# First version of a fused GroupNorm, gated 1x1 convolution, linear attention and top-2 mixture-of-experts kernel, with hand-placed semaphores on five engine streams and split float32r matmuls

A Trainium2 kernel in raw Bass, reviewed for correctness before it was run.

## The reference

~~~python
import numpy as np
import jax
import jax.numpy as jnp
def _softmax(x, axis=-1):
    return jax.nn.softmax(x, axis=axis)
def _gelu(x):
    return jax.nn.gelu(x, approximate=True)
def _silu(x):
    return jax.nn.silu(x)
def _sigmoid(x):
    return jax.nn.sigmoid(x)
def _layernorm(x, axis=-1, eps=1e-05):
    m = jnp.mean(x, axis=axis, keepdims=True)
    v = jnp.var(x, axis=axis, keepdims=True)
    return (x - m) / jnp.sqrt(v + eps)
def _scatter_add(tgt, idx, src, axis=0):
    return tgt.at[idx].add(src)
def _segment_sum(src, seg, n):
    return jax.ops.segment_sum(src, seg, n)
kernel_name = 'mk_conv_attn_hybrid_d2_conv_nchw256_r4_91917a'
def setup_inputs(seed: int=0):
    np.random.seed(seed)
    _w = jnp.asarray
    def _rec_inputs():
        import jax
        import jax.numpy as jnp
        _gk = jax.random.key(seed)
        x = 7.22e-05 + 1 * jax.random.normal(jax.random.fold_in(_gk, 1), (32, 64, 32, 32), jnp.float32)
        return x
    x = _rec_inputs()
    def _L0_conv_setup():
        import jax, jax.numpy as jnp
        import numpy as np
        B, C, H, W = (32, 64, 32, 32)
        IC, MC, OC = (16, 16, 64)
        key = jax.random.key(seed)
        k = jax.random.split(key, 7)
        s = 1.0 / np.sqrt(C)
        s2 = 1.0 / np.sqrt(IC * MC)
        return {'x': jax.random.normal(k[0], (B, C, H, W), dtype=jnp.float32), 'info_w': jax.random.uniform(k[1], (IC, C), jnp.float32, -s, s), 'info_b': jax.random.uniform(k[2], (IC,), jnp.float32, -s, s), 'mask_w': jax.random.uniform(k[3], (MC, C), jnp.float32, -s, s), 'mask_b': jax.random.uniform(k[4], (MC,), jnp.float32, -s, s), 'out_w': jax.random.uniform(k[5], (OC, IC * MC), jnp.float32, -s2, s2), 'out_b': jax.random.uniform(k[6], (OC,), jnp.float32, -s2, s2)}
    _L0_conv_all = _L0_conv_setup()
    _L0_conv_in = {k: v for k, v in _L0_conv_all.items() if k in ('info_w', 'info_b', 'mask_w', 'mask_b', 'out_w', 'out_b')}
    del _L0_conv_all
    def _L1_attn_setup():
        import jax, jax.numpy as jnp
        import numpy as np
        NHEAD = 8
        ATT_EPS = 1e-06
        LN_EPS = 1e-05
        def _layernorm(x, g, b):
            mu = jnp.mean(x, axis=-1, keepdims=True)
            var = jnp.mean(jnp.square(x - mu), axis=-1, keepdims=True)
            return (x - mu) * jax.lax.rsqrt(var + LN_EPS) * g + b
        key = jax.random.key(seed)
        ks = jax.random.split(key, 7)
        N, L, C = (4, 4096, 64)
        s = 1.0 / np.sqrt(C)
        return {'x': jax.random.normal(ks[0], (N, L, C), jnp.float32), 'Wq': jax.random.normal(ks[1], (C, C), jnp.float32) * s, 'Wk': jax.random.normal(ks[2], (C, C), jnp.float32) * s, 'Wv': jax.random.normal(ks[3], (C, C), jnp.float32) * s, 'Wm': jax.random.normal(ks[4], (C, C), jnp.float32) * s, 'W1': jax.random.normal(ks[5], (2 * C, 2 * C), jnp.float32) * (1.0 / np.sqrt(2 * C)), 'W2': jax.random.normal(ks[6], (2 * C, C), jnp.float32) * (1.0 / np.sqrt(2 * C)), 'g1': jnp.ones((C,), jnp.float32), 'b1': jnp.zeros((C,), jnp.float32), 'g2': jnp.ones((C,), jnp.float32), 'b2': jnp.zeros((C,), jnp.float32)}
    _L1_attn_all = _L1_attn_setup()
    _L1_attn_in = {k: v for k, v in _L1_attn_all.items() if k in ('Wq', 'Wk', 'Wv', 'Wm', 'W1', 'W2', 'g1', 'b1', 'g2', 'b2')}
    del _L1_attn_all
    def _L1_ffn_setup():
        import jax, jax.numpy as jnp
        import numpy as np
        B, T, D, H, E = (16, 1024, 64, 128, 8)
        key = jax.random.key(seed)
        ks = jax.random.split(key, 5)
        x = jax.random.normal(ks[0], (B, T, D), dtype=jnp.float32)
        gate_w = jax.random.normal(ks[1], (D, E), dtype=jnp.float32) * 0.02
        gate_b = jnp.zeros((E,), dtype=jnp.float32)
        W1 = jax.random.normal(ks[2], (E, D, H), dtype=jnp.float32) * 0.02
        b1 = jnp.zeros((E, H), dtype=jnp.float32)
        W2 = jax.random.normal(ks[3], (E, H, D), dtype=jnp.float32) * 0.02
        b2 = jnp.zeros((E, D), dtype=jnp.float32)
        return {'x': x, 'gate_w': gate_w, 'gate_b': gate_b, 'W1': W1, 'b1': b1, 'W2': W2, 'b2': b2}
    _L1_ffn_all = _L1_ffn_setup()
    _L1_ffn_in = {k: v for k, v in _L1_ffn_all.items() if k in ('gate_w', 'gate_b', 'W1', 'b1', 'W2', 'b2')}
    del _L1_ffn_all
    return {'x': x, 'L0_conv_info_w': _L0_conv_in['info_w'], 'L0_conv_info_b': _L0_conv_in['info_b'], 'L0_conv_mask_w': _L0_conv_in['mask_w'], 'L0_conv_mask_b': _L0_conv_in['mask_b'], 'L0_conv_out_w': _L0_conv_in['out_w'], 'L0_conv_out_b': _L0_conv_in['out_b'], 'L1_attn_Wq': _L1_attn_in['Wq'], 'L1_attn_Wk': _L1_attn_in['Wk'], 'L1_attn_Wv': _L1_attn_in['Wv'], 'L1_attn_Wm': _L1_attn_in['Wm'], 'L1_attn_W1': _L1_attn_in['W1'], 'L1_attn_W2': _L1_attn_in['W2'], 'L1_attn_g1': _L1_attn_in['g1'], 'L1_attn_b1': _L1_attn_in['b1'], 'L1_attn_g2': _L1_attn_in['g2'], 'L1_attn_b2': _L1_attn_in['b2'], 'L1_ffn_gate_w': _L1_ffn_in['gate_w'], 'L1_ffn_gate_b': _L1_ffn_in['gate_b'], 'L1_ffn_W1': _L1_ffn_in['W1'], 'L1_ffn_b1': _L1_ffn_in['b1'], 'L1_ffn_W2': _L1_ffn_in['W2'], 'L1_ffn_b2': _L1_ffn_in['b2']}
def reference(x, L0_conv_info_w, L0_conv_info_b, L0_conv_mask_w, L0_conv_mask_b, L0_conv_out_w, L0_conv_out_b, L1_attn_Wq, L1_attn_Wk, L1_attn_Wv, L1_attn_Wm, L1_attn_W1, L1_attn_W2, L1_attn_g1, L1_attn_b1, L1_attn_g2, L1_attn_b2, L1_ffn_gate_w, L1_ffn_gate_b, L1_ffn_W1, L1_ffn_b1, L1_ffn_W2, L1_ffn_b2):
    import jax
    import jax.numpy as jnp
    def _L0_conv_ref(x, info_w, info_b, mask_w, mask_b, out_w, out_b):
        import jax, jax.numpy as jnp
        import numpy as np
        B, C, H, W = (32, 64, 32, 32)
        IC, MC, OC = (16, 16, 64)
        info = jax.nn.relu(jnp.einsum('ic,bchw->bihw', info_w, x) + info_b[None, :, None, None])
        mask = jax.nn.sigmoid(jnp.einsum('mc,bchw->bmhw', mask_w, x) + mask_b[None, :, None, None])
        expanded = (mask[:, :, None, :, :] * info[:, None, :, :, :]).reshape(x.shape[0], MC * IC, x.shape[2], x.shape[3])
        out = jax.nn.relu(jnp.einsum('oe,behw->bohw', out_w, expanded) + out_b[None, :, None, None])
        return out
    def _L1_attn_ref(x, Wq, Wk, Wv, Wm, W1, W2, g1, b1, g2, b2):
        import jax, jax.numpy as jnp
        import numpy as np
        NHEAD = 8
        ATT_EPS = 1e-06
        LN_EPS = 1e-05
        def _layernorm(x, g, b):
            mu = jnp.mean(x, axis=-1, keepdims=True)
            var = jnp.mean(jnp.square(x - mu), axis=-1, keepdims=True)
            return (x - mu) * jax.lax.rsqrt(var + LN_EPS) * g + b
        N, L, C = x.shape
        H = NHEAD
        D = C // H
        q = (x @ Wq).reshape(N, L, H, D)
        k = (x @ Wk).reshape(N, L, H, D)
        v = (x @ Wv).reshape(N, L, H, D)
        Q = jax.nn.elu(q) + 1.0
        K = jax.nn.elu(k) + 1.0
        v = v / L
        KV = jnp.einsum('nshd,nshv->nhdv', K, v)
        Z = 1.0 / (jnp.einsum('nlhd,nhd->nlh', Q, K.sum(axis=1)) + ATT_EPS)
        msg = jnp.einsum('nlhd,nhdv,nlh->nlhv', Q, KV, Z) * L
        msg = msg.reshape(N, L, C) @ Wm
        msg = _layernorm(msg, g1, b1)
        h = jnp.concatenate([x, msg], axis=-1) @ W1
        h = jax.nn.relu(h) @ W2
        msg = _layernorm(h, g2, b2)
        return x + msg
    def _L1_ffn_ref(x, gate_w, gate_b, W1, b1, W2, b2):
        import jax, jax.numpy as jnp
        import numpy as np
        B, T, D, H, E = (16, 1024, 64, 128, 8)
        Bb, Tt, Dd = x.shape
        Ee = gate_w.shape[1]
        xf = x.reshape(-1, Dd)
        N = xf.shape[0]
        logits = xf @ gate_w + gate_b
        probs = jax.nn.softmax(logits, axis=-1)
        top2_vals, top2_idx = jax.lax.top_k(probs, 2)
        cw = jnp.zeros((N, Ee), dtype=xf.dtype).at[jnp.arange(N)[:, None], top2_idx].add(top2_vals)
        def step(acc, params):
            w1, bb1, w2, bb2, we = params
            h = jax.nn.gelu(xf @ w1 + bb1, approximate=False)
            y = h @ w2 + bb2
            return (acc + we[:, None] * y, None)
        out, _ = jax.lax.scan(step, jnp.zeros_like(xf), (W1, b1, W2, b2, cw.T))
        return out.reshape(Bb, Tt, Dd)
    def _gn(v, G=32, eps=1e-05):
        B_, C_, H_, W_ = v.shape
        g = v.reshape(B_, G, C_ // G, H_, W_)
        m = jnp.mean(g, axis=(2, 3, 4), keepdims=True)
        s = jnp.var(g, axis=(2, 3, 4), keepdims=True)
        return ((g - m) / jnp.sqrt(s + eps)).reshape(v.shape)
    def _ln_c(v, eps=1e-06):
        m = jnp.mean(v, axis=1, keepdims=True)
        s = jnp.var(v, axis=1, keepdims=True)
        return (v - m) / jnp.sqrt(s + eps)
    def _ln_t(v, eps=1e-05):
        m = jnp.mean(v, axis=-1, keepdims=True)
        s = jnp.var(v, axis=-1, keepdims=True)
        return (v - m) / jnp.sqrt(s + eps)
    def _to_tokens(v):
        B_, C_, H_, W_ = v.shape
        return v.reshape(B_, C_, H_ * W_).transpose(0, 2, 1)
    def _from_tokens(t, like):
        B_, C_, H_, W_ = like.shape
        return t.transpose(0, 2, 1).reshape(B_, C_, H_, W_)
    x = x + _L0_conv_ref(_gn(x), L0_conv_info_w, L0_conv_info_b, L0_conv_mask_w, L0_conv_mask_b, L0_conv_out_w, L0_conv_out_b)
    t = _to_tokens(x)
    t = t + _L1_attn_ref(_ln_t(t), L1_attn_Wq, L1_attn_Wk, L1_attn_Wv, L1_attn_Wm, L1_attn_W1, L1_attn_W2, L1_attn_g1, L1_attn_b1, L1_attn_g2, L1_attn_b2)
    t = t + _L1_ffn_ref(_ln_t(t), L1_ffn_gate_w, L1_ffn_gate_b, L1_ffn_W1, L1_ffn_b1, L1_ffn_W2, L1_ffn_b2)
    x = _from_tokens(t, x)
    return x
_drawn_inputs = setup_inputs
def setup_inputs(seed=0):
    import zlib
    import numpy as np
    out = dict(_drawn_inputs(seed))
    spreads = {'L1_attn_g1': (1.0, 0.2),
     'L1_attn_b1': (0.0, 0.1),
     'L1_attn_g2': (1.0, 0.2),
     'L1_attn_b2': (0.0, 0.1),
     'L1_ffn_gate_b': (0.0, 0.8),
     'L1_ffn_b1': (0.0, 0.8),
     'L1_ffn_b2': (0.0, 0.8)}
    factors = {'L0_conv_mask_w': 2.686, 'L1_ffn_gate_w': 6.185, 'L1_ffn_W1': 8.0, 'L1_ffn_W2': 8.0}
    for name, (base, spread) in spreads.items():
        noise = np.random.default_rng([zlib.crc32(name.encode()), seed]).standard_normal(out[name].shape)
        drawn = base * np.exp(spread * noise) if base else spread * noise
        out[name] = jnp.asarray(drawn.astype(out[name].dtype))
    for name, factor in factors.items():
        out[name] = (out[name] * factor).astype(out[name].dtype)
    return out
~~~

## The kernel

A first version; none has passed the check yet.

The kernel runs the whole block on chip. Two images share the 128 partitions as (image, channel), four such pairs go through each trip, and four trips cover the batch. Normalisation means and the replication of masks and router weights are expressed as matmuls against small constant matrices, with rsqrt and the attention reciprocal built from Ln and Exp. The router and the expert first layer keep fp32-like accuracy by splitting operands into a rounded float32r part and a residual. Every engine has its own loop, and per-stage counting semaphores order the reuse of four two-bank PSUM tensors and the shared `BIG` scratch.

~~~python
from contextlib import ExitStack
import numpy as np
import concourse.bass as bass
from concourse import mybir
F32 = mybir.dt.float32
F32R = mybir.dt.float32r
ALU = mybir.AluOpType
ACT = mybir.ActivationFunctionType
AX_X = mybir.AxisListType.X
P = 128
C = 64
IMGS = 32
T = 1024
PAIRS = IMGS // 2
G = 4
ITERS = PAIRS // G
CH = 512
NCH = T // CH
TB = T // P
IC = 16
E = 8
HD = 8
HID = 128
EP = E // 2
STEPS = 2 * EP
VW = P + 2
LN_EPS = 1e-5
ATT_EPS = 1e-6
LNS = 4
COLS = {}
_at = 0
for _name, _width in [
    ("wim", 64), ("ow", 2 * C), ("center", P), ("mean", P), ("wq", P), ("wk", P), ("wv", P),
    ("wm_t", P), ("w1", HID), ("w2_t", HID), ("headmask", P), ("pairavg", P), ("ident", P),
    ("fold", C), ("w2e", E * C), ("gw", E), ("gb", 2 * TB * E), ("rank", 2 * TB * E), ("cols", 32),
]:
    COLS[_name] = (_at, _width)
    _at += _width
NW = _at
B_IM, B_OUT, G1, B1, G2, B2, EPS, AEPS, B1E, B2E = 0, 1, 2, 3, 4, 5, 6, 7, 8, 16
NREP = 6
NSEL = 2 * EP
ROUTER = 16
def build(nc, x, wpack, w1e, reps, out):
    xd = x.rearrange("(n two) c t -> n (two c) t", two=2)
    od = out.rearrange("(n two) c t -> n (two c) t", two=2)
    with ExitStack() as ctx:
        def sb(name, shape, dt=F32):
            return ctx.enter_context(nc.sbuf_tensor(name, shape, dt))
        def sem(name):
            return ctx.enter_context(nc.semaphore(name))
        def sems(name):
            return [sem(f"{name}{g}") for g in range(G)]
        W = sb("W", [P, NW])
        X = sb("X", [P, G, T])
        XN = sb("XN", [P, G, T])
        T1 = sb("T1", [P, G, T])
        T2 = sb("T2", [P, G, T])
        BIG = sb("BIG", [P, G, 4, T])
        S = sb("S", [P, G, 2, T], F32R)
        CT = sb("CT", [P, 2, T], F32R)
        CHL = sb("CHL", [P, G, 2, P])
        KVM = sb("KVM", [P, G, 2, P])
        WMC = sb("WMC", [P, P])
        W2C = sb("W2C", [P, C])
        W1G = sb("W1G", [P, HID])
        BH = sb("BH", [P, 1])
        BT = sb("BT", [P, 1])
        WEH = sb("WEH", [P, E, HID], F32R)
        WEL = sb("WEL", [P, E, HID], F32R)
        GWH = sb("GWH", [P, E], F32R)
        GWL = sb("GWL", [P, E], F32R)
        REP = sb("REP", [P, NREP + NSEL, P], F32R)
        ST = sb("ST", [P, G, 32])
        R = [ctx.enter_context(nc.psum_tensor(f"R{g}", [P, T], F32)) for g in range(G)]
        def w(name, rows=slice(0, P)):
            a, n = COLS[name]
            return W[rows, a:a + n]
        def col(k, rows=slice(0, P)):
            a = COLS["cols"][0] + k
            return W[rows, a:a + 1]
        def half(c):
            return slice(c * CH, (c + 1) * CH)
        def img(k):
            return slice(k * C, (k + 1) * C)
        Q = [BIG[:, g, 0, :] for g in range(G)]
        K = [BIG[:, g, 1, :] for g in range(G)]
        V = [BIG[:, g, 2:4, :].rearrange("p a t -> p (a t)")[:, 0:TB * VW].rearrange("p (j c) -> p j c", c=VW)
             for g in range(G)]
        U = [[BIG[:, g, k, :] for k in range(2)] for g in range(G)]
        HA = [[BIG[:, g, 2 + k, :] for k in range(2)] for g in range(G)]
        H = [BIG[:, 0, k, :] for k in range(4)]
        ACC = [BIG[:, 1, k, :] for k in range(4)]
        TM = [BIG[:, 2, k, :] for k in range(2)]
        CW = [BIG[:, 3, k, :] for k in range(2)]
        w_in = sem("w_in")
        ct_zero = sem("ct_zero")
        prep_split = sem("prep_split")
        prep_pe = sem("prep_pe")
        prep_done = sem("prep_done")
        x_in = sems("x_in")
        gn_part = sem("gn_part")
        gn_stat = sem("gn_stat")
        gn_dev = sem("gn_dev")
        gn_avg = sem("gn_avg")
        gn_var = sem("gn_var")
        gn_rstd = sem("gn_rstd")
        gn_ln = sem("gn_ln")
        gn_done = sem("gn_done")
        im_ps = sem("im_ps")
        im_act = sem("im_act")
        hl_high = sem("hl_high")
        hl_done = sem("hl_done")
        rep_ps = sem("rep_ps")
        ir_done = sem("ir_done")
        prod_done = sem("prod_done")
        oc_ps = sem("oc_ps")
        oc_act = sem("oc_act")
        x1_done = sem("x1_done")
        ln_ps = sem("ln_ps")
        ln_sq = sem("ln_sq")
        ln_cp = sem("ln_cp")
        ln_var = sem("ln_var")
        ln_log = sem("ln_log")
        ln_rstd = sem("ln_rstd")
        ln_done = sem("ln_done")
        qk_ps = sem("qk_ps")
        qk_exp = sem("qk_exp")
        qk_min = sem("qk_min")
        qk_done = sem("qk_done")
        v_ps = sem("v_ps")
        v_done = sem("v_done")
        kv_ps = sem("kv_ps")
        kv_done = sem("kv_done")
        den_ps = sem("den_ps")
        den_log = sem("den_log")
        den_done = sem("den_done")
        num_ps = sem("num_ps")
        msg_done = sem("msg_done")
        u_in = sems("u_in")
        h_ps = sem("h_ps")
        h_done = sem("h_done")
        y2_done = sem("y2_done")
        x2_done = sem("x2_done")
        ln_mul = sem("ln_mul")
        sp_high = sem("sp_high")
        s_in = sems("s_in")
        gate_ps = sem("gate_ps")
        lg_done = sem("lg_done")
        lg_shifted = sem("lg_shifted")
        gate_exp = sem("gate_exp")
        cw_done = sem("cw_done")
        cwt_ps = sem("cwt_ps")
        cwt_done = sem("cwt_done")
        ct_in = [sem(f"ct_in{b}") for b in range(2)]
        l1_ps = sem("l1_ps")
        gelu_done = sem("gelu_done")
        cwb_ps = sem("cwb_ps")
        cwb_done = sem("cwb_done")
        y_ps = sem("y_ps")
        comb_done = sem("comb_done")
        acc_done = sem("acc_done")
        fin_ps = sem("fin_ps")
        fin_done = sem("fin_done")
        out_done = sems("out_done")
        ones_set = sem("ones_set")
        dve_prep = sem("dve_prep")
        router = sem("router")
        ct_high = sem("ct_high")
        def nth(n, g):
            return (n - 1) * G + g + 1
        US = G * STEPS
        ADDS = STEPS - 2
        def adds(u):
            return u // EP * (EP - 1) + max(u % EP - 1, 0)
        def gt(k):
            return T1[:, :, P * k:P * k + P]
        def rows(t):
            return t.rearrange("p g (r e) -> p g r e", e=E)
        block = ctx.enter_context(nc.Block())
        @block.sync
        def _(sp):
            sp.dma_start(W[:, :], wpack).then_inc(w_in, 16)
            sp.dma_start(BIG[:, 0, 0, :], w1e).then_inc(w_in, 16)
            sp.dma_start(BIG[:, 0, 1:3, :].rearrange("p a t -> p (a t)")[:, 0:(NREP + NSEL) * P],
                         reps).then_inc(w_in, 16)
            for g in range(G):
                sp.dma_start(X[:, g, :], xd[g]).then_inc(x_in[g], 16)
            def iteration(i, load_next):
                for g in range(G):
                    sp.wait_ge(ln_done, nth(i * LNS + 2, g))
                    for k in range(2):
                        sp.dma_start(U[g][k][0:C, :], XN[img(k), g, :]).then_inc(u_in[g], 16)
                        sp.dma_start(U[g][k][C:P, :], T2[img(k), g, :]).then_inc(u_in[g], 16)
                for g in range(G):
                    sp.wait_ge(ln_done, nth(i * LNS + 4, g))
                    for k in range(2):
                        sp.dma_start(S[0:C, g, k, :].bitcast(F32), XN[img(k), g, :]).then_inc(s_in[g], 16)
                        sp.dma_start(S[C:P, g, k, :].bitcast(F32), T2[img(k), g, :]).then_inc(s_in[g], 16)
                sp.wait_ge(cwt_done, i + 1)
                for g in range(G):
                    if g >= 2:
                        sp.wait_ge(cwb_ps, i * US + (g - 1) * STEPS)
                    for part in range(2):
                        sp.dma_start(
                            CT[16 * part:16 * part + 16, g % 2, :].bitcast(F32),
                            CHL[:, g, part, :]).then_inc(ct_in[g % 2], 16)
                    if g >= 1:
                        store(i, g - 1, load_next)
                store(i, G - 1, load_next)
            def store(i, g, load_next):
                sp.wait_ge(fin_done, i * G + g + 1)
                sp.dma_start(od[i * G + g], X[:, g, :]).then_inc(out_done[g], 16)
                if load_next:
                    sp.wait_ge(out_done[g], i * 16 + 16)
                    sp.dma_start(X[:, g, :], xd[i * G + G + g]).then_inc(x_in[g], 16)
            with sp.Fori(0, ITERS - 1) as i:
                iteration(i, True)
            iteration(ITERS - 1, False)
            for g in range(G):
                sp.wait_ge(out_done[g], ITERS * 16)
        @block.tensor
        def _(pe):
            mm = nc.tensor.matmul
            def cover(dst, lhsT, rhs):
                for c in range(NCH):
                    last = mm(dst[:, half(c)], lhsT, rhs[:, half(c)], start=True, stop=True)
                return last
            pe.wait_ge(w_in, 48)
            mm(R[0][:, 0:P], w("wm_t"), w("center"), start=True, stop=True).then_inc(prep_pe, 1)
            mm(R[1][:, 0:C], w("w2_t"), w("center")[:, 0:C], start=True, stop=True).then_inc(prep_pe, 1)
            mm(R[2][:, 0:1], w("w1"), col(B1), start=True, stop=True).then_inc(prep_pe, 1)
            pe.wait_ge(prep_done, 1)
            with pe.Fori(0, ITERS) as i:
                def norm(g, k):
                    pe.wait_ge(ln_sq, nth(i * LNS + k, g))
                    cover(R[g], w("mean"), T1[:, g, :]).then_inc(ln_var, 1)
                for g in range(G):
                    pe.wait_ge(gn_stat, nth(i + 1, g))
                    mm(R[g][:, 0:2], w("pairavg"), ST[:, g, 12:14], start=True, stop=True).then_inc(gn_avg, 1)
                for g in range(G):
                    pe.wait_ge(gn_done, nth(i + 1, g))
                    cover(R[g][0:C, :], w("wim"), XN[:, g, :]).then_inc(im_ps, 1)
                for u in range(NREP):
                    for g in range(G):
                        if u == 0:
                            pe.wait_ge(hl_done, nth(i + 1, g))
                        elif u % 3 == 1:
                            pe.wait_ge(ir_done, nth(i * 2 + u // 3 + 1, g))
                        else:
                            pe.wait_ge(prod_done, nth(i * 4 + (u + 1) // 3 + u // 3, g))
                        cover(R[g], REP[:, u, :], S[:, g, 0, :]).then_inc(rep_ps, 1)
                for g in range(G):
                    pe.wait_ge(prod_done, nth(i * 4 + 4, g))
                    for c in range(NCH):
                        for h in range(2):
                            for k in range(2):
                                last = mm(R[g][img(k), half(c)], w("ow")[:, C * h:C * h + C],
                                          BIG[:, g, 2 * k + h, half(c)], start=(h == 0), stop=(h == 1))
                    last.then_inc(oc_ps, 1)
                for g in range(G):
                    pe.wait_ge(x1_done, nth(i + 1, g))
                    cover(R[g], w("center"), X[:, g, :]).then_inc(ln_ps, 1)
                for g in range(G):
                    norm(g, 1)
                for g in range(G):
                    pe.wait_ge(ln_done, nth(i * LNS + 1, g))
                    cover(R[g], w("wq"), XN[:, g, :]).then_inc(qk_ps, 1)
                for g in range(G):
                    pe.wait_ge(qk_done, nth(i * 2 + 1, g))
                    for j in range(TB):
                        last = mm(R[g][:, P * j:P * j + P], XN[:, g, P * j:P * j + P], w("wk"),
                                  start=True, stop=True)
                    last.then_inc(qk_ps, 1)
                for g in range(G):
                    pe.wait_ge(qk_done, nth(i * 2 + 2, g))
                    for j in range(TB):
                        last = mm(R[g][:, P * j:P * j + P], XN[:, g, P * j:P * j + P], w("wv"),
                                  start=True, stop=True)
                    last.then_inc(v_ps, 1)
                for g in range(G):
                    pe.wait_ge(v_done, nth(i + 1, g))
                    pe.wait_ge(ones_set, nth(i + 1, g))
                    for j in range(TB):
                        last = mm(R[g][:, 0:VW], K[g][:, P * j:P * j + P], V[g][:, j, :],
                                  start=(j == 0), stop=(j == TB - 1))
                    last.then_inc(kv_ps, 1)
                for g in range(G):
                    pe.wait_ge(kv_done, nth(i + 1, g))
                    cover(R[g], KVM[:, g, 1, :], Q[g]).then_inc(den_ps, 1)
                for g in range(G):
                    pe.wait_ge(den_done, nth(i + 1, g))
                    cover(R[g], KVM[:, g, 0, :], Q[g]).then_inc(num_ps, 1)
                for g in range(G):
                    pe.wait_ge(msg_done, nth(i + 1, g))
                    cover(R[g], WMC[:, :], T2[:, g, :]).then_inc(ln_ps, 1)
                for g in range(G):
                    norm(g, 2)
                for k in range(2):
                    for g in range(G):
                        if k == 0:
                            pe.wait_ge(u_in[g], i * 64 + 64)
                        else:
                            pe.wait_ge(h_done, nth(i * 2 + 1, g))
                        cover(R[g], W1G[:, :], U[g][k]).then_inc(h_ps, 1)
                for g in range(G):
                    pe.wait_ge(h_done, nth(i * 2 + 2, g))
                    for c in range(NCH):
                        for k in range(2):
                            last = mm(R[g][img(k), half(c)], W2C[:, :], HA[g][k][:, half(c)],
                                      start=True, stop=True)
                    last.then_inc(ln_ps, 1)
                for g in range(G):
                    norm(g, 3)
                for g in range(G):
                    pe.wait_ge(x2_done, nth(i + 1, g))
                    cover(R[g], w("center"), X[:, g, :]).then_inc(ln_ps, 1)
                for g in range(G):
                    norm(g, 4)
                for g in range(G):
                    pe.wait_ge(s_in[g], i * 64 + 64)
                    for k in range(2):
                        for j in range(TB):
                            o = (k * TB + j) * E
                            for n, gw in enumerate((GWH, GWL)):
                                last = mm(R[g][:, o:o + E], S[:, g, k, P * j:P * j + P], gw[:, :],
                                          start=(n == 0), stop=(n == 1))
                    last.then_inc(gate_ps, 1)
                def second(u):
                    if u >= 1:
                        pe.wait_ge(comb_done, i * US + u)
                    if u >= 1 and u % STEPS == 0:
                        pe.wait_ge(fin_done, i * G + u // STEPS)
                    pe.wait_ge(gelu_done, i * 2 * US + 2 * u + 2)
                    for c in range(NCH):
                        for e in range(2):
                            ex = 2 * (u % EP) + e
                            last = mm(R[2][img(e), half(c)], w("w2e")[:, C * ex:C * ex + C],
                                      H[2 * (u % 2) + e][:, half(c)], start=True, stop=True)
                    last.then_inc(y_ps, 1)
                def finish(g):
                    pe.wait_ge(comb_done, i * US + (g + 1) * STEPS)
                    pe.wait_ge(acc_done, i * G * ADDS + (g + 1) * ADDS)
                    for c in range(NCH):
                        for k in range(2):
                            last = mm(R[2][img(k), half(c)], w("fold"), ACC[2 * (g % 2) + k][:, half(c)],
                                      start=True, stop=True)
                    last.then_inc(fin_ps, 1)
                for u in range(US):
                    g, k, ep = u // STEPS, u // EP % 2, u % EP
                    for e in range(2):
                        if u >= 1:
                            pe.wait_ge(gelu_done, i * 2 * US + 2 * (u - 1) + e + 1)
                        else:
                            pe.wait_ge(lg_done, nth(i + 1, e))
                        ex = 2 * ep + e
                        for c in range(NCH):
                            mm(R[e][:, half(c)], WEH[:, ex, :], S[:, g, k, half(c)], start=True, stop=False)
                            last = mm(R[e][:, half(c)], WEL[:, ex, :], S[:, g, k, half(c)],
                                      start=False, stop=True)
                        last.then_inc(l1_ps, 1)
                    if u == 0:
                        pe.wait_ge(lg_done, nth(i + 1, G - 1))
                        pe.wait_ge(cw_done, i + 1)
                        for s in range(G):
                            last = nc.tensor.transpose(R[3][:, P * s:P * s + P], T1[:, s, 0:P], w("ident"))
                        last.then_inc(cwt_ps, 1)
                        pe.wait_ge(cwt_done, i + 1)
                    if u >= STEPS + 1 and u % STEPS == 1:
                        finish(u // STEPS - 1)
                    if u % STEPS == 0:
                        pe.wait_ge(ct_in[g % 2], (i * (G // 2) + g // 2 + 1) * 32)
                    if u >= 1:
                        pe.wait_ge(cwb_done, i * US + u)
                    cover(R[3], REP[:, NREP + k * EP + ep, :], CT[:, g % 2, :]).then_inc(cwb_ps, 1)
                    if u >= 1:
                        second(u - 1)
                second(US - 1)
                finish(G - 1)
        @block.scalar
        def _(act):
            a = nc.scalar.activation
            act.wait_ge(w_in, 48)
            a(BT[:, :], col(B_IM), ACT.Copy, scale=0.5).then_inc(prep_split, 1)
            act.wait_ge(prep_done, 1)
            act.wait_ge(prep_split, 1)
            with act.Fori(0, ITERS) as i:
                def rstd(g, k, src, dst, log, done, per):
                    a(dst, src, ACT.Ln, bias=col(EPS)).then_inc(log, 1)
                    act.wait_ge(log, nth(i * per + k, g))
                    a(dst, dst, ACT.Exp, scale=-0.5).then_inc(done, 1)
                def norm(k):
                    for g in range(G):
                        act.wait_ge(ln_cp, nth(i * LNS + k, g))
                        a(T1[:, g, :], T2[:, g, :], ACT.Square).then_inc(ln_sq, 1)
                    for g in range(G):
                        act.wait_ge(ln_var, nth(i * LNS + k, g))
                        rstd(g, k, R[g][:, :], T1[:, g, :], ln_log, ln_rstd, LNS)
                nc.scalar.preload_act_table_set("natural_log_exp_and_others")
                for g in range(G):
                    act.wait_ge(gn_var, nth(i + 1, g))
                    rstd(g, 1, ST[:, g, 20:21], ST[:, g, 21:22], gn_ln, gn_rstd, 1)
                nc.scalar.preload_act_table_set("exp_and_others")
                for g in range(G):
                    act.wait_ge(im_ps, nth(i + 1, g))
                    a(T1[0:32, g, :], R[g][0:32, :], ACT.Relu, bias=col(B_IM, slice(0, 32)))
                    a(T1[32:64, g, :], R[g][32:64, :], ACT.Tanh, bias=BT[32:64, :], scale=0.5)\
                        .then_inc(im_act, 1)
                for k in range(2):
                    for g in range(G):
                        act.wait_ge(rep_ps, nth(i * NREP + 3 * k + 1, g))
                        a(T2[:, g, :], R[g][:, :], ACT.Copy).then_inc(ir_done, 1)
                for g in range(G):
                    act.wait_ge(oc_ps, nth(i + 1, g))
                    a(T1[:, g, :], R[g][:, :], ACT.Relu, bias=col(B_OUT), scale=0.5).then_inc(oc_act, 1)
                nc.scalar.preload_act_table_set("natural_log_exp_and_others")
                norm(1)
                for k in range(2):
                    for g in range(G):
                        act.wait_ge(qk_ps, nth(i * 2 + k + 1, g))
                        a(T1[:, g, :], R[g][:, :], ACT.Exp).then_inc(qk_exp, 1)
                for g in range(G):
                    act.wait_ge(v_ps, nth(i + 1, g))
                    a(V[g][:, :, 0:P], R[g][:, :].rearrange("p (j c) -> p j c", c=P), ACT.Copy)\
                        .then_inc(v_done, 1)
                for g in range(G):
                    act.wait_ge(den_ps, nth(i + 1, g))
                    a(T1[:, g, :], R[g][:, :], ACT.Ln, bias=col(AEPS)).then_inc(den_log, 1)
                for g in range(G):
                    act.wait_ge(den_log, nth(i + 1, g))
                    a(T1[:, g, :], T1[:, g, :], ACT.Exp, scale=-1.0).then_inc(den_done, 1)
                norm(2)
                for k in range(2):
                    for g in range(G):
                        act.wait_ge(h_ps, nth(i * 2 + k + 1, g))
                        a(HA[g][k], R[g][:, :], ACT.Relu, bias=BH[:, :]).then_inc(h_done, 1)
                norm(3)
                norm(4)
                act.wait_ge(lg_shifted, i + 1)
                a(gt(1), gt(0), ACT.Exp).then_inc(gate_exp, 1)
                nc.scalar.preload_act_table_set("gelu_and_others")
                for u in range(US):
                    for e in range(2):
                        ex = 2 * (u % EP) + e
                        act.wait_ge(l1_ps, i * 2 * US + 2 * u + e + 1)
                        if u >= 2:
                            act.wait_ge(y_ps, i * US + u - 1)
                        a(H[2 * (u % 2) + e], R[e][:, :], ACT.Gelu, bias=col(B1E + ex)).then_inc(gelu_done, 1)
                    act.wait_ge(cwb_ps, i * US + u + 1)
                    if u >= 2:
                        act.wait_ge(comb_done, i * US + u - 1)
                    a(CW[u % 2], R[3][:, :], ACT.Copy).then_inc(cwb_done, 1)
        @block.gpsimd
        def _(pool):
            add = lambda dst, src: nc.gpsimd.tensor_tensor(dst, src, dst, ALU.add)
            nc.gpsimd.memset(CT[:, :, :].bitcast(F32), 0.0).then_inc(ct_zero, 1)
            with pool.Fori(0, ITERS) as i:
                for g in range(G):
                    pool.wait_ge(oc_act, nth(i + 1, g))
                    add(X[:, g, :], T1[:, g, :]).then_inc(x1_done, 1)
                    nc.gpsimd.memset(V[g][:, :, P:VW], 1.0).then_inc(ones_set, 1)
                for g in range(G):
                    pool.wait_ge(y2_done, nth(i + 1, g))
                    add(X[:, g, :], T2[:, g, :]).then_inc(x2_done, 1)
                for u in range(US):
                    if u % EP:
                        pool.wait_ge(comb_done, i * US + u + 1)
                        if u % EP > 1:
                            pool.wait_ge(acc_done, i * G * ADDS + adds(u))
                        add(ACC[2 * (u // STEPS % 2) + u // EP % 2], TM[u % 2]).then_inc(acc_done, 1)
        @block.vector
        def _(dve):
            v = nc.vector
            dve.wait_ge(w_in, 48)
            raw = BIG[:, 0, 0, :].rearrange("p (e h) -> p e h", h=HID)
            v.tensor_copy(WEH[:, :, :], raw).then_inc(dve_prep, 1)
            v.tensor_copy(GWH[:, :], w("gw")).then_inc(dve_prep, 1)
            v.tensor_copy(REP[:, :, :], BIG[:, 0, 1:3, :].rearrange("p a t -> p (a t)")
                          [:, 0:(NREP + NSEL) * P].rearrange("p (n c) -> p n c", c=P)).then_inc(dve_prep, 1)
            dve.wait_ge(dve_prep, 2)
            v.tensor_tensor(WEL[:, :, :], raw, WEH[:, :, :].bitcast(F32), ALU.subtract).then_inc(dve_prep, 1)
            v.tensor_tensor(GWL[:, :], w("gw"), GWH[:, :].bitcast(F32), ALU.subtract).then_inc(dve_prep, 1)
            v.tensor_scalar(W1G[:, :], w("w1"), col(G1), None, ALU.mult).then_inc(dve_prep, 1)
            dve.wait_ge(prep_pe, 3)
            v.tensor_copy(WMC[:, :], R[0][:, 0:P]).then_inc(dve_prep, 1)
            v.tensor_copy(W2C[:, :], R[1][:, 0:C]).then_inc(dve_prep, 1)
            v.tensor_copy(BH[:, :], R[2][:, 0:1]).then_inc(dve_prep, 1)
            dve.wait_ge(dve_prep, 9)
            dve.wait_ge(ct_zero, 1)
            v.memset(ST[:, 0, 30:31], 0.0).then_inc(prep_done, 1)
            with dve.Fori(0, ITERS) as i:
                def norm(k, dst):
                    for g in range(G):
                        dve.wait_ge(ln_ps, nth(i * LNS + k, g))
                        v.tensor_copy(T2[:, g, :], R[g][:, :]).then_inc(ln_cp, 1)
                    if dst is not None:
                        for g in range(G):
                            dve.wait_ge(ln_cp, nth(i * LNS + k, g))
                            dve.wait_ge(ln_rstd, nth(i * LNS + k, g))
                            v.tensor_tensor(dst[:, g, :], T2[:, g, :], T1[:, g, :], ALU.mult)\
                                .then_inc(ln_mul if k == 4 else ln_done, 1)
                for g in range(G):
                    dve.wait_ge(x_in[g], i * 16 + 16)
                    for c in range(NCH):
                        ins = v.bn_stats(ST[:, g, 6 * c:6 * c + 6], X[:, g, half(c)])
                    ins.then_inc(gn_part, 1)
                for g in range(G):
                    dve.wait_ge(gn_part, nth(i + 1, g))
                    v.memset(ST[:, g, 31:32], 0.0)
                    v.bn_aggr(ST[:, g, 12:14], ST[:, g, 0:12]).then_inc(gn_stat, 1)
                for g in range(G):
                    dve.wait_ge(gn_avg, nth(i + 1, g))
                    dve.wait_ge(gn_stat, nth(i + 1, g))
                    v.tensor_tensor(ST[:, g, 14:15], ST[:, g, 12:13], R[g][:, 0:1], ALU.subtract)\
                        .then_inc(gn_dev, 1)
                for g in range(G):
                    dve.wait_ge(gn_dev, nth(i + 1, g))
                    v.scalar_tensor_tensor(out=ST[:, g, 20:21], in0=ST[:, g, 14:15], scalar=ST[:, g, 14:15],
                                           in1=R[g][:, 1:2], op0=ALU.mult, op1=ALU.add).then_inc(gn_var, 1)
                for g in range(G):
                    dve.wait_ge(gn_rstd, nth(i + 1, g))
                    v.tensor_scalar(XN[:, g, :], X[:, g, :], R[g][:, 0:1], ST[:, g, 21:22],
                                    ALU.subtract, ALU.mult).then_inc(gn_done, 1)
                for g in range(G):
                    dve.wait_ge(im_act, nth(i + 1, g))
                    v.tensor_copy(S[0:C, g, 0, :], T1[0:C, g, :]).then_inc(hl_high, 1)
                for g in range(G):
                    dve.wait_ge(hl_high, nth(i + 1, g))
                    v.tensor_tensor(S[C:P, g, 0, :], T1[0:C, g, :], S[0:C, g, 0, :].bitcast(F32),
                                    ALU.subtract).then_inc(hl_done, 1)
                for k in range(2):
                    for h in range(2):
                        for g in range(G):
                            if h == 0:
                                dve.wait_ge(ir_done, nth(i * 2 + k + 1, g))
                            dve.wait_ge(rep_ps, nth(i * NREP + 3 * k + h + 2, g))
                            v.scalar_tensor_tensor(out=BIG[:, g, 2 * k + h, :], in0=R[g][:, :], scalar=1.0,
                                                   in1=T2[:, g, :], op0=ALU.add, op1=ALU.mult)\
                                .then_inc(prod_done, 1)
                norm(1, XN)
                for k, dst in enumerate((Q, K)):
                    for g in range(G):
                        dve.wait_ge(qk_exp, nth(i * 2 + k + 1, g))
                        v.tensor_scalar(T1[:, g, :], T1[:, g, :], 1.0, None, ALU.min).then_inc(qk_min, 1)
                    for g in range(G):
                        dve.wait_ge(qk_min, nth(i * 2 + k + 1, g))
                        v.scalar_tensor_tensor(out=dst[g], in0=R[g][:, :], scalar=0.0, in1=T1[:, g, :],
                                               op0=ALU.max, op1=ALU.add).then_inc(qk_done, 1)
                for g in range(G):
                    dve.wait_ge(kv_ps, nth(i + 1, g))
                    v.tensor_tensor(KVM[:, g, 0, :], R[g][:, 0:P], w("headmask"), ALU.mult)
                    v.tensor_scalar(KVM[:, g, 1, :], w("headmask"), R[g][:, P:P + 1], None, ALU.mult)\
                        .then_inc(kv_done, 1)
                for g in range(G):
                    dve.wait_ge(den_done, nth(i + 1, g))
                    dve.wait_ge(num_ps, nth(i + 1, g))
                    v.tensor_tensor(T2[:, g, :], R[g][:, :], T1[:, g, :], ALU.mult).then_inc(msg_done, 1)
                norm(2, T2)
                norm(3, None)
                for g in range(G):
                    dve.wait_ge(ln_cp, nth(i * LNS + 3, g))
                    dve.wait_ge(ln_rstd, nth(i * LNS + 3, g))
                    v.scalar_tensor_tensor(out=T2[:, g, :], in0=T2[:, g, :], scalar=col(G2), in1=T1[:, g, :],
                                           op0=ALU.mult, op1=ALU.mult).then_inc(ln_done, 1)
                for g in range(G):
                    dve.wait_ge(ln_done, nth(i * LNS + 3, g))
                    v.scalar_tensor_tensor(out=T2[:, g, :], in0=T2[:, g, :], scalar=col(B2), in1=XN[:, g, :],
                                           op0=ALU.add, op1=ALU.add).then_inc(y2_done, 1)
                norm(4, T2)
                for g in range(G):
                    dve.wait_ge(ln_mul, nth(i + 1, g))
                    v.tensor_copy(XN[:, g, :].bitcast(F32R), T2[:, g, :]).then_inc(sp_high, 1)
                for g in range(G):
                    dve.wait_ge(sp_high, nth(i + 1, g))
                    v.tensor_tensor(T2[:, g, :], T2[:, g, :], XN[:, g, :], ALU.subtract).then_inc(ln_done, 1)
                steps = [0]
                def link(ins):
                    steps[0] += 1
                    ins.then_inc(router, 1)
                    dve.wait_ge(router, i * ROUTER + steps[0])
                def per_token(t):
                    return t.unsqueeze(3).broadcast_to([P, G, 2 * TB, E])
                best = T1[:, :, 6 * P:6 * P + 2 * TB]
                for g in range(G):
                    dve.wait_ge(gate_ps, nth(i + 1, g))
                    ins = v.tensor_tensor(T1[:, g, 0:P], R[g][:, 0:P], w("gb"), ALU.add)
                    ins.then_inc(lg_done, 1)
                dve.wait_ge(lg_done, nth(i + 1, G - 1))
                link(v.reduce_max(best, rows(gt(0)), AX_X))
                v.tensor_tensor(rows(gt(0)), rows(gt(0)), per_token(best), ALU.subtract).then_inc(lg_shifted, 1)
                dve.wait_ge(gate_exp, i + 1)
                def pick(values, chosen):
                    link(v.reduce_max(best, rows(values), AX_X))
                    link(v.tensor_tensor(rows(chosen), rows(values), per_token(best), ALU.is_equal))
                    for g in range(G):
                        ins = v.tensor_tensor(chosen[:, g, :], chosen[:, g, :], w("rank"), ALU.mult)
                    link(ins)
                    link(v.reduce_max(best, rows(chosen), AX_X))
                    link(v.tensor_tensor(rows(chosen), rows(chosen), per_token(best), ALU.is_equal))
                pick(gt(1), gt(2))
                link(v.scalar_tensor_tensor(out=gt(3), in0=gt(2), scalar=-2.0, in1=gt(1),
                                            op0=ALU.mult, op1=ALU.add))
                pick(gt(3), gt(4))
                link(v.tensor_tensor(gt(2), gt(2), gt(4), ALU.add))
                link(v.tensor_tensor(gt(2), gt(2), gt(1), ALU.mult))
                link(v.reduce_sum(best, rows(gt(1)), AX_X))
                link(v.reciprocal(best, best))
                for g in range(G):
                    ins = v.tensor_tensor(
                        T1[:, g, 0:P].rearrange("p (k e j) -> p k j e", k=2, e=E),
                        T1[:, g, 2 * P:3 * P].rearrange("p (k j e) -> p k j e", k=2, e=E),
                        best[:, g, :].rearrange("p (k j) -> p k j", k=2).unsqueeze(3)
                        .broadcast_to([P, 2, TB, E]), ALU.mult)
                ins.then_inc(cw_done, 1)
                assert steps[0] == ROUTER
                dve.wait_ge(cwt_ps, i + 1)
                trans = R[3][:, 0:G * P].rearrange("p (g t) -> p g t", g=G)
                v.tensor_copy(CHL[:, :, 0, :].bitcast(F32R), trans).then_inc(ct_high, 1)
                dve.wait_ge(ct_high, i + 1)
                v.tensor_tensor(CHL[:, :, 1, :], trans, CHL[:, :, 0, :], ALU.subtract).then_inc(cwt_done, 1)
                def finish(g):
                    dve.wait_ge(fin_ps, i * G + g + 1)
                    v.tensor_tensor(X[:, g, :], R[2][:, :], X[:, g, :], ALU.add).then_inc(fin_done, 1)
                for u in range(US):
                    ep = u % EP
                    if u >= 1 and u % STEPS == 0:
                        finish(u // STEPS - 1)
                    dve.wait_ge(y_ps, i * US + u + 1)
                    dve.wait_ge(cwb_done, i * US + u + 1)
                    if ep and u >= 2 and (u - 2) % EP:
                        dve.wait_ge(acc_done, i * G * ADDS + adds(u - 1))
                    dst = TM[u % 2] if ep else ACC[2 * (u // STEPS % 2) + u // EP % 2]
                    v.scalar_tensor_tensor(out=dst, in0=R[2][:, :], scalar=col(B2E + ep), in1=CW[u % 2],
                                           op0=ALU.add, op1=ALU.mult).then_inc(comb_done, 1)
                finish(G - 1)
def kernel(**inputs):
    import concourse.bacc as bacc
    from concourse.bass_utils import run_bass_kernel_spmd
    f = lambda n: np.asarray(inputs[n])
    wp = np.zeros((P, NW), np.float32)
    def put(name, a, rows=0, at=0):
        a = np.atleast_2d(a)
        c = COLS[name][0] + at
        wp[rows:rows + a.shape[0], c:c + a.shape[1]] = a
    info, mask, ow = f("L0_conv_info_w"), f("L0_conv_mask_w"), f("L0_conv_out_w")
    wm, w1, w2 = f("L1_attn_Wm"), f("L1_attn_W1"), f("L1_attn_W2")
    centre = np.eye(C, dtype=np.float32) - np.float32(1 / C)
    for k in range(2):
        r = k * C
        put("wim", info.T, r, IC * k)
        put("wim", mask.T, r, 2 * IC + IC * k)
        put("center", centre, r, r)
        put("mean", np.full((C, C), 1 / C, np.float32), r, r)
        put("wq", f("L1_attn_Wq"), r, r)
        put("wk", f("L1_attn_Wk"), r, r)
        put("wv", f("L1_attn_Wv"), r, r)
        put("wm_t", wm.T, r, r)
        put("gw", f("L1_ffn_gate_w"), r)
        put("fold", np.eye(C, dtype=np.float32), r)
        put("cols", f("L0_conv_info_b")[:, None], IC * k, B_IM)
        put("cols", f("L0_conv_mask_b")[:, None], 2 * IC + IC * k, B_IM)
        put("cols", f("L0_conv_out_b")[:, None], r, B_OUT)
        put("cols", f("L1_attn_g2")[:, None], r, G2)
        put("cols", f("L1_attn_b2")[:, None], r, B2)
    for h in range(2):
        put("ow", ow.T[P * h:P * h + P], 0, C * h)
    put("w1", w1)
    put("w2_t", w2.T)
    put("headmask", np.kron(np.eye(P // HD), np.ones((HD, HD))).astype(np.float32))
    put("pairavg", np.kron(np.eye(C), np.full((2, 2), 0.5)).astype(np.float32))
    put("ident", np.eye(P, dtype=np.float32))
    put("cols", np.ones((C, 1), np.float32), 0, G1)
    put("cols", f("L1_attn_g1")[:, None], C, G1)
    put("cols", f("L1_attn_b1")[:, None], C, B1)
    put("cols", np.full((P, 1), LN_EPS, np.float32), 0, EPS)
    put("cols", np.full((P, 1), ATT_EPS, np.float32), 0, AEPS)
    put("gb", np.broadcast_to(np.tile(f("L1_ffn_gate_b"), 2 * TB), (P, 2 * TB * E)))
    put("rank", np.broadcast_to(np.tile(np.arange(E, 0, -1, dtype=np.float32), 2 * TB), (P, 2 * TB * E)))
    we1, we2 = f("L1_ffn_W1"), f("L1_ffn_W2")
    for e in range(E):
        put("w2e", we2[e], 0, C * e)
        put("cols", f("L1_ffn_b1")[e][:, None], 0, B1E + e)
        put("cols", f("L1_ffn_b2")[e][:, None], C * (e % 2), B2E + e // 2)
    w1e = np.concatenate([we1.transpose(1, 0, 2).reshape(C, E * HID)] * 2, axis=0)
    reps = np.zeros((P, NREP + NSEL, P), np.float32)
    for k in range(2):
        for part in range(2):
            for o in range(P):
                reps[C * part + IC * k + o % IC, 3 * k, o] = 1
                for h in range(2):
                    reps[C * part + 2 * IC + IC * k + o // IC + HD * h, 3 * k + 1 + h, o] = 1
                for ep in range(EP):
                    reps[16 * part + E * k + 2 * ep + o // C, NREP + EP * k + ep, o] = 1
    nc = bacc.Bacc("TRN2", target_bir_lowering=False, num_devices=1)
    xs = f("x")
    arrays = {"x": np.ascontiguousarray(xs.reshape(IMGS, C, T)), "wpack": wp,
              "w1e": np.ascontiguousarray(w1e), "reps": reps.reshape(P, -1)}
    aps = [nc.dram_tensor(n, a.shape, F32, kind="ExternalInput").ap() for n, a in arrays.items()]
    out = nc.dram_tensor("out", (IMGS, C, T), F32, kind="ExternalOutput").ap()
    build(nc, *aps, out)
    r = run_bass_kernel_spmd(nc, [arrays], core_ids=[0])
    return r.results[0]["out"].reshape(xs.shape)
~~~

## The check

The check is the build for the chip, then a run in the instruction-level simulator with its race detector on. The run must end, and the outputs must be finite and agree with the reference within bounds. The ways it can end:

A. it passes
B. a data race: two accesses to the same memory (SBUF, PSUM or DRAM) that nothing orders, a PSUM bank conflict among them
C. a semaphore race: a wait that different increments can meet, or an increment or clear that is not ordered with a wait and can change what the wait sees
D. deadlock or hang: instructions wait on each other for ever, whether the build finds the cycle, the simulator stops, or the run times out
E. NaN or inf turns up in an output or on the way
F. wrong values: finite, but they differ from the reference by more than the check allows
G. a read of memory that was never written or still holds another tile's data, or an access out of bounds
H. the build refuses the kernel: no space, an operand or instruction that the hardware rules do not allow, or a check of the builder such as low-precision accumulation
I. the chip stops the program with an error

## The review, before the run

**Space.** The SBUF tensors sum to about 207,300 bytes per partition, against the roughly 208 KiB (212,992 bytes) the Trainium skill's SBUF page leaves usable. `R` is 4 × 4 KiB, exactly the eight banks. There are 87 semaphores.

**PSUM handover.**
- GroupNorm: PE rewrites `R[g]` only after `gn_done`.
- Replication: the waits resolve to `ir_done` 1 and 2 for u=1 and 4, and `prod_done` 1, 2, 3 for u=2, 3, 5. Each is the last reader of `R[g]`.
- LN: `ln_cp`, `ln_sq`, `ln_var`, `ln_rstd` form a chain, with four rounds per trip matching `LNS`.
- Q/K: DVE reads `R[g]` after `qk_exp`/`qk_min`, so ACT and DVE never share the bank.
- Experts: `R[0]`, `R[1]` wait on `lg_done`, then `gelu_done`. `R[2]` waits on `comb_done` and, at u%8==0, `fin_done`. `R[3]` waits on `cwt_done`, then `cwb_done`.
- Next trip: the last `cwb_done` reaches PE through DVE's `gn_stat`.
- The `oc` groups for k=0 and k=1 interleave in one bank but occupy partitions 0–63 and 64–127. Per the Trainium skill's PSUM page, a start clears only the quadrants it writes.

**Reuse of BIG.**
- `V`'s ones are set after `oc_act`, hence after the convolution's reads. PE waits on both `v_done` and `ones_set`.
- ACT's V copy and Pool's ones are unordered for g=3, but columns 0:128 and 128:130 are disjoint.
- `TM`: u=5 waits for 3 adds and u=7 for 4. u=6 has no wait but is covered by u=5.
- `ACC` parity is protected by `finish(g-2)`.
- `H` waits on `y_ps` u-1, and `CW` on `comb_done` u-1.

**DMA counts.**
- `u_in` and `s_in`: 4 × 16 = 64 per trip.
- `ct_in`: 32 per use. The g=2 load waits for `cwb_ps` 8, after PE has passed the g=0 wait, so increments cannot mix.
- `x_in`: one initial load plus three reloads, with DVE waiting up to 64. Each reload follows `out_done`.

**Deadlock.** At u=9 PE issues `finish(0)` before `second(8)`, and `second(8)` needs `fin_done` 1. DVE runs `finish(0)` before waiting for y of u=8. SP has issued the g=1 `CT` load before it blocks in `store`. No cycle found. `ROUTER` counts 1+5+1+5+4 = 16.

**Same-engine dependencies.** Read-after-write on DVE and ACT is guarded: `gn_dev`, `hl_high`, `qk_min`, `ln_mul`, `sp_high`, `ct_high`, `link`, `ln_log`, `den_log`.

**Numerics.**
- For a two-channel group, dev² is equal on both channels, so var = dev² + average var is right.
- `(tanh+1)*info` with scale 0.5 is the sigmoid product.
- min(exp,1)+max(q,0) is elu+1, and the L factors cancel.
- `g1`, `b1` fold into `W1G`, `BH`.
- The rank trick gives lowest-index ties.
- `CT` row 8k+e, column 128j+t matches `reps` and the token order.
- Split operands leave near-fp32 logits. A top-2 flip is possible only at a near tie.

**Uninitialised reads.** `CT` rows 32–127 are zeroed and ordered by `ct_zero`. `S` is written on all 128 partitions before both of its uses.

**Least trusted.** The float32r operands that DMA and memset fill through an fp32 view: `S[0:C, g, k, :].bitcast(F32)`, the `CT` loads and the `CT` memset. The residuals in `T2` and `CHL[:, :, 1, :]` are never rounded. A builder rule that every producer of a float32r operand must round would refuse this. The bitcast does avoid a casting DMA, which the Trainium skill's DMA page restricts to GpSimd. Next comes the `CT` load itself, whose sides are [16,1024] and [128,128]: equal in count and order but different in shape. Neither is shown to be illegal, and the ordering is closed everywhere traced.

Chances: A 0.52, B 0.08, C 0.04, D 0.03, E 0.02, F 0.07, G 0.02, H 0.21, I 0.01.
Forecast: A

## The result

The version passed the check.

## Why

The run ended and the outputs were finite and within bounds. The race detector and the build raised nothing. The mechanisms below come from reading the code; no variant of it was run.

**Expert pipeline, PE against DVE.** `second(8)` waits for `fin_done` 1 because u=8 is a multiple of `STEPS`. DVE gives that increment in its own `finish(0)`, after `fin_ps`. PE calls `finish(u // STEPS - 1)` at u=9 ahead of `second(u - 1)`, so `fin_ps` is already issued. With the two calls swapped, PE would wait on DVE and DVE on PE (not run).

**`TM` reuse between DVE and Pool.** The guard is `if ep and u >= 2 and (u - 2) % EP`, waiting for `adds(u - 1)`. At u=5 it asks for 3 adds and at u=7 for 4. At u=6 there is no wait, since step 4 wrote `ACC`. `TM[0]` was last read for step 2, whose add is the second and falls under u=5's wait. Without the u=5 wait, DVE could overwrite `TM[1]` while Pool still reads step 3; `y_ps` and `comb_done` say nothing about Pool (not run).

**Normalisation counts.** `ln_done` must rise four times per pair and trip. After its rstd the fourth round has three DVE stages (product, rounded copy, residual), and `.then_inc(ln_mul if k == 4 else ln_done, 1)` keeps the product from counting. Otherwise SP's wait for round 4 could pass before `XN` holds the rounded part (not run).

**`CT` double buffer.** Two loads give 32 increments per use. Before the g=2 load SP waits `cwb_ps` 8, so PE has read g=0 and passed its `ct_in[0]` wait. A second path covers this: `store(i, 0)` comes earlier in SP's order and waits `fin_done` 1, and PE issues that `finish(0)` after the u=8 `cwb_ps` matmul.

**PSUM groups.** The two open convolution groups in a bank write partitions 0–63 and 64–127, which are different quadrants. The gate packs 16 small groups per pair into one bank, but each closes (`stop=(n == 1)`) before the next starts. With n outermost in that loop, a later start would clear the bits of groups still open (not run).

**Same-engine chains.** Dependent DVE steps carry waits, such as `link` with 16 increments per trip, equal to `ROUTER`. The `assert` checks that equality at build.

**float32r operands.** The review's main doubt was a refusal of operands filled through `.bitcast(F32)`. The build accepted the DMAs, the memset and the unrounded residuals. It also accepted the `CT` load from [128,128] to [16,1024]. Row-major order sends row 64k+8e+j, column t to row 8k+e, column 128j+t, which is what `reps` selects.

**Numerics.** `S` keeps high part and residual on the two partition halves, against `REP` in the replication, `GWH` and `GWL` in the router, and `WEH` and `WEL` in the experts; `CT` keeps its two parts on rows 0–15 and 16–31, against `REP`. Group variance is average variance plus squared deviation, and `min(exp, 1) + max(q, 0)` is elu plus one.

The evidence does not settle the size of the error margin. Nor does it say how near any token came to a different top-2 choice, or whether each wait is needed.

## On a chip

The pass leaves open the accuracy of the chained Ln, Exp, Tanh and Gelu lookups and of float32r matmuls fed with unrounded residuals; errors ahead of the router could move a near-tied top-2 choice. It also leaves open run time and behaviour under the chip's real engine timing. This rests on the code's use of those functions and operands; no run shown measures this kernel on a chip.

## The review in hindsight

The forecast was right. What decided it was resolving the waits to numbers: `prod_done` 1, 2, 3 for the replication rounds, 3 and 4 adds for `TM`, 16 for `ROUTER`, and PE's order of `finish(0)` before `second(8)`. Those are places where a race or deadlock could have sat, and each was closed by a line.

The largest doubt, 0.21 on a build refusal, concerned float32r operands filled through an fp32 view. The review said that neither this nor the reshaping `CT` load was "shown to be illegal" and did not turn the doubt into a forecast. The build accepted both.

Two gaps remain. Under PSUM handover it treated only the convolution's interleaving and passed over the gate, where 16 groups share one bank and, with a start in every group, closing each before the next start keeps them right. On numerics, "Split operands leave near-fp32 logits" carries no error figure. Neither gap changed the outcome.

## What to carry to other kernels

In a kernel with hand-placed semaphores, resolve each wait to a number for the first, a middle and the last step, and name the last reader it stands for. Where a step has no wait, find the earlier wait that covers it.
When two engines hand one PSUM tensor back and forth, compare the order of calls in each stream, since the same waits can pass or deadlock depending on that order.
When several accumulation groups share a bank, check that each closes before the next start, or that they write different quadrants.
